# A change to a kernel

A Trainium2 kernel in raw Bass. Each change is traced through the code before it is run; then its result is given, and at the end why.

## The inputs

The reference program's inputs, by name, type and shape:

~~~text
L0_attn_x: float32 [2, 2048, 128]
L0_attn_w_q: float32 [128, 1024]
L0_attn_w_k: float32 [128, 1024]
L0_attn_w_v: float32 [128, 2048]
L0_attn_w_a: float32 [128, 16]
L0_attn_w_b: float32 [128, 16]
L0_attn_w_g: float32 [128, 2048]
L0_attn_w_out: float32 [2048, 128]
L0_attn_A_log: float32 [16]
L0_attn_dt_bias: float32 [16]
L0_attn_conv_q: float32 [1024, 4]
L0_attn_conv_k: float32 [1024, 4]
L0_attn_conv_v: float32 [2048, 4]
L0_attn_norm_w: float32 [128]
L0_ffn_wqkv: float32 [2, 128, 1536]
L0_ffn_q_scale: float32 [2, 64]
L0_ffn_k_scale: float32 [2, 64]
L0_ffn_wo: float32 [2, 512, 128]
L0_ffn_ln_g: float32 [2, 128]
L0_ffn_ln_b: float32 [2, 128]
L0_ffn_w1: float32 [2, 128, 682]
L0_ffn_b1: float32 [2, 682]
L0_ffn_w2: float32 [2, 341, 128]
L0_ffn_b2: float32 [2, 128]
L1_attn_time_maa_x: float32 [128]
L1_attn_time_maa: float32 [4, 1, 1, 128]
L1_attn_maa_w1: float32 [128, 128]
L1_attn_maa_w2: float32 [4, 32, 128]
L1_attn_decay_w1: float32 [64, 128]
L1_attn_decay_w2: float32 [64, 128]
L1_attn_aaa_w1: float32 [16, 128]
L1_attn_aaa_w2: float32 [16, 128]
L1_attn_kkk_w1: float32 [16, 128]
L1_attn_kkk_w2: float32 [16, 128]
L1_attn_gate_w1: float32 [128, 128]
L1_attn_gate_w2: float32 [128, 128]
L1_attn_ma_w1: float32 [16, 128]
L1_attn_ma_w2: float32 [16, 128]
L1_attn_mk_w1: float32 [16, 128]
L1_attn_mk_w2: float32 [16, 128]
L1_attn_time_decay: float32 [128]
L1_attn_time_faaaa: float32 [128]
L1_attn_time_aaaaa: float32 [128]
L1_attn_time_misc_a: float32 [128]
L1_attn_time_misc_k: float32 [128]
L1_attn_Wr: float32 [128, 128]
L1_attn_Wk: float32 [128, 128]
L1_attn_Wv: float32 [128, 128]
L1_attn_Wo: float32 [128, 128]
L1_attn_ln_w: float32 [128]
L1_attn_ln_b: float32 [128]
L1_ffn_wqkv: float32 [2, 128, 1536]
L1_ffn_q_scale: float32 [2, 64]
L1_ffn_k_scale: float32 [2, 64]
L1_ffn_wo: float32 [2, 512, 128]
L1_ffn_ln_g: float32 [2, 128]
L1_ffn_ln_b: float32 [2, 128]
L1_ffn_w1: float32 [2, 128, 682]
L1_ffn_b1: float32 [2, 682]
L1_ffn_w2: float32 [2, 341, 128]
L1_ffn_b2: float32 [2, 128]
~~~

## The kernel

This version passes the check below. Parts that the changes do not touch are left out, as marked.

~~~python
from contextlib import ExitStack, contextmanager
import numpy as np
import concourse.bass as bass
from concourse import mybir
F32 = mybir.dt.float32
ALU = mybir.AluOpType
ACT = mybir.ActivationFunctionType
AX_X = mybir.AxisListType.X
P = 128
B, T, D = 2, 2048, 128
NC = T // P
HALF = P // 2
# ... lines 13 to 38 left out
class Signal:
    def __init__(self, sem, per, primed=False):
        self.sem, self.per, self.primed = sem, per, primed
# ... lines 42 to 44 left out
    def now(self, turn, k=None):
        k = self.per - 1 if k is None else k
        return self.sem, turn * self.per + (self.per * self.primed + k + 1)
    def before(self, turn, k=None):
        assert self.primed
        k = self.per - 1 if k is None else k
        return self.sem, turn * self.per + (k + 1)
# ... lines 52 to 67 left out
        self.eng, self.sem, self.per, self.k, self.turn = eng, sem, per, 0, 0
# ... lines 69 to 76 left out
H, DK, DV, TAPS, G = 16, 64, 128, 4, 4
HG = H // G
QKV = 2 * H * DK + H * DV
PAD = TAPS - 1
# ... lines 81 to 110 left out
def gated_delta(nc, A, cst, xT, x1T, sems):
    names = ["w_q", "w_k", "w_v", "w_a", "w_b", "w_g", "w_out", "A_log", "dt_bias", "conv_q", "conv_k", "conv_v", "norm_w"]
    W = {n: A["L0_attn_" + n] for n in names}
    with ExitStack() as ctx:
        def sb(name, shape):
            return ctx.enter_context(nc.sbuf_tensor("gd_" + name, shape, F32))
# ... lines 117 to 123 left out
        S = sb("S", [P, H // 2, DV])
# ... lines 125 to 174 left out
        kT = sb("kT", [P, H // 2, P])
# ... lines 176 to 193 left out
        Tm, o, R = gV, decay, v
# ... lines 195 to 209 left out
        proj_mm, proj_out = sig("proj_mm", 12), sig("proj_out", 12)
# ... lines 211 to 213 left out
        kd_s = sig("k_decayed", G)
        gate_s = sig("gate_scaled", 1)
        kk_mm, nA_s = sig("kk_mm", G), sig("nA", G)
        kq_mm, PT_s = sig("kq_mm", G), sig("PT", G)
# ... lines 218 to 223 left out
        ks_mm, R_s = sig("ks_mm", G), sig("R", G)
        d_mm, dl_s = sig("d_mm", G), sig("delta", G)
        qs_mm, o1_s = sig("qs_mm", G), sig("o_state", G)
        pd_mm, o_s = sig("pd_mm", G), sig("o", G)
        s_mm, Sd_s, S_s = sig("s_mm", G), sig("S_decayed", G), sig("S", G, primed=True)
# ... lines 229 to 236 left out
        def bank(gi):
            return ps[gi][:].rearrange("p (h x) -> p h x", h=HG)
        def half(gi):
            return slice(64 * (gi % 2), 64 * (gi % 2) + 64)
        def pair(h):
            return (h // 8) * 4 + h % 4
        def even(t, h0, h1, s):
            return t[:, h0:h1].rearrange("p h (n two s) -> p h n two s", two=2, s=s)[:, :, :, 0, :]
        def diagonal(t, q):
            return t[BASE * q:BASE * (q + 1), :, BASE * q:BASE * (q + 1)]
        def of_group(gi, part):
            first = H * part + 8 * (gi // 2)
            return qk[:, first:first + 8].rearrange("p (k two) x -> p two k x", two=2)[:, gi % 2]
        def k_dec(gi):
            return of_group(gi, 0)
        with nc.Block() as block:
            @block.sync
            def _(sp):
                def turn(n):
                    sp.wait_ge(*nA_s.now(n))
                    for q in range(NB):
                        sp.dma_start(blocks_dram[q].rearrange("h k m -> k h m"), diagonal(nA, q)).then_inc(blk_out.sem, 16)
                    sp.wait_ge(*blk_out.now(n))
                    sp.dma_start(sysL.rearrange("p k m -> p (k m)"), blocks_dram.rearrange("q h k m -> (q h) (k m)")).then_inc(blk_in.sem, 16)
                    sp.wait_ge(*inv_s.now(n))
                    sp.dma_start(inverse_dram.rearrange("q h i j -> (q h) (i j)"), sysT.rearrange("p i j -> p (i j)")).then_inc(inv_out.sem, 16)
                    sp.wait_ge(*Tm_zero.now(n))
                    sp.wait_ge(*inv_out.now(n))
                    for q in range(NB):
                        sp.dma_start(diagonal(Tm, q), inverse_dram[q].rearrange("h i j -> i h j")).then_inc(T_in.sem, 16)
                with sp.Fori(0, B * NC) as n:
                    turn(n)
                sp.wait_ge(*T_in.now(B * NC - 1))
            @block.tensor
            def _(pe):
                w = lambda pair_: pe.wait_ge(*pair_)
                ident = cst[:, C_IDENT:C_IDENT + P]
                def project(n, i):
                    if 2 <= i < 4 or i >= 6:
                        w(proj_out.now(n, i - 2))
                    elif i >= 4:
                        w(t_out.now(n, i - 2))
                    for t in range(TAPS if i < 8 else 1):
                        ins = pe.matmul(ps[4 + i % 2][:], xwin[:, t:t + P] if i < 8 else xwin[:, PAD:PAD + P],
                                        taps[:, t, 512 * SLICE[i]:512 * (SLICE[i] + 1)] if i < 8 else w_g[:, 512 * (i - 8):512 * (i - 7)],
                                        start=(t == 0), stop=(t == TAPS - 1 or i >= 8))
                    ins.then_inc(proj_mm.sem, 1)
                def early(n):
                    w(win.now(n))
                    pe.matmul(ps[6][:, 0:2 * H], xwin[:, PAD:PAD + P], w_ab[:], start=True, stop=True).then_inc(ab_mm.sem, 1)
                    for i in range(4):
                        project(n, i)
                def turn_qk(n, part):
                    w((kn_s if part else qn_s).now(n))
                    for q in range(2):
                        m = 2 * (1 - part) + q
                        w(proj_out.now(n, 2 + q) if m < 2 else t_out.now(n, q))
                        for k in range(4):
                            first = H * part + 8 * q + 2 * k
                            ins = pe.transpose(ps[4 + q][:, P * k:P * (k + 1)], qk[:, first:first + 2].rearrange("p h x -> p (h x)"), ident)
                        ins.then_inc(t_mm.sem, 1)
                def k_products(n, part):
                    for g0 in range(0, G, 2):
                        w(t_out.now(n, 2 * (1 - part) + g0 // 2))
                        w(exp_s.now(n, g0 + 1) if part else nA_s.now(n, g0 + 1))
                        for k in range(HG):
                            for gi in (g0, g0 + 1):
                                at = pair(HG * gi + k)
                                ins = pe.matmul(bank(gi)[:, k], kT[half(gi), at], (kT if part else qT)[half(gi), at], start=True, stop=True)
                                if k == HG - 1:
                                    ins.then_inc((kk_mm if part else kq_mm).sem, 1)
                def decay_sums(n):
                    w(g_s.now(n))
                    pe.matmul(ps[6][:, 0:H], cst[:, C_UPTO:C_UPTO + P], g[:], start=True, stop=True)
                    pe.matmul(ps[6][:, H:2 * H], cst[:, C_ONES:C_ONES + P], g[:], start=True, stop=True).then_inc(c_mm.sem, 1)
                    for gi in range(G):
                        w(gV_s.now(n, gi)); w(yT_s.before(n, gi))
                        pe.matmul(ps[gi][:], cst[:, C_LATER:C_LATER + P], heads(gV, gi), start=True, stop=True).then_inc(log_mm.sem, 1)
                def turn_T(n, gi, level):
                    for k in range(HG):
                        ins = pe.transpose(ps[4 + gi][:, P * k:P * (k + 1)], Tm[:, HG * gi + k], ident)
                    ins.then_inc(x_mm.sem, 1)
                def late(n, b):
                    for i in range(5, 12):
# ... lines 321 to 336 stand in the diff
                            for gi in (g0, g0 + 1):
                                at = pair(HG * gi + k)
# ... lines 339 to 344 stand in the diff
                        turn_T(n, gi, 0)
                    for l, s in enumerate(LEVELS):
                        for gi in range(G):
                            w(Tl_s.now(n, G * (l - 1) + gi) if l else R_s.now(n, gi))
                            for k in range(HG):
                                h = HG * gi + k
                                if s == HALF:
                                    ins = pe.matmul(ps[gi][HALF:P, 64 * k:64 * (k + 1)], nA[:, h, HALF:P], Tm[:, h, 0:HALF], start=True, stop=True)
                                else:
                                    ins = pe.matmul(ps[gi][:, 64 * k:64 * (k + 1)], nA[:, h], even(Tm, h, h + 1, s)[:, 0], start=True, stop=True)
                            ins.then_inc(z_mm.sem, 1)
                        for gi in range(G):
                            w(z_s.now(n, G * l + gi)); w(x_s.now(n, G * l + gi))
                            for k in range(HG):
                                h = HG * gi + k
                                if s == HALF:
                                    ins = pe.matmul(ps[gi][0:HALF, 64 * k:64 * (k + 1)], Z[:, h], X[:, h, HALF:P], start=True, stop=True)
                                else:
                                    ins = pe.matmul(ps[gi][:, 64 * k:64 * (k + 1)], X[:, h], Z[:, h], start=True, stop=True)
                            ins.then_inc(tz_mm.sem, 1)
                        if s < HALF:
                            for gi in range(G):
                                w(Tl_s.now(n, G * l + gi))
                                turn_T(n, gi, l + 1)
                    for gi in range(G):
                        w(Tl_s.now(n, G * (NL - 1) + gi))
                        for k in range(HG):
                            h = HG * gi + k
                            ins = pe.matmul(bank(gi)[:, k], X[:, h], R[:, h], start=True, stop=True)
                        ins.then_inc(d_mm.sem, 1)
                    for gi in range(G):
                        w(dl_s.now(n, gi))
                        for k in range(HG):
                            h = HG * gi + k
                            ins = pe.matmul(bank(gi)[:, k], PT[:, h], delta[:, h], start=True, stop=True)
                        ins.then_inc(pd_mm.sem, 1)
                    for g0 in range(0, G, 2):
                        w(o_s.now(n, g0 + 1)); w(kd_s.now(n, g0 + 1))
                        for k in range(HG):
                            for gi in (g0, g0 + 1):
                                ins = pe.matmul(bank(gi)[half(gi), k], k_dec(gi)[:, k], delta[:, HG * gi + k], start=True, stop=True)
                                if k == HG - 1:
                                    ins.then_inc(s_mm.sem, 1)
                def turn_y(n):
                    for gi in range(G):
                        w(y_s.now(n, gi)); w(S_s.now(n, gi))
                        for k in range(HG):
                            ins = pe.transpose(bank(gi)[:, k], y[:, HG * gi + k], ident)
                        ins.then_inc(yt_mm.sem, 1)
                def output(n, groups):
                    for gi in groups:
                        w(yT_s.now(n, gi))
                        for k in range(HG):
                            h = HG * gi + k
                            ins = pe.matmul(ps[7][:, 0:P], w_out[:, h], yT[:, h], start=(h == 0), stop=(h == H - 1))
                    if G - 1 in groups:
                        ins.then_inc(out_mm.sem, 1)
                def mid(n):
                    turn_qk(n, 1)
                    decay_sums(n)
                    k_products(n, 1)
                    turn_qk(n, 0)
                    project(n, 4)
                    k_products(n, 0)
                def tail_and_mid(n):
                    turn_y(n)
                    output(n, range(0, G // 2))
                    turn_qk(n + 1, 1)
                    decay_sums(n + 1)
                    output(n, range(G // 2, G))
                    k_products(n + 1, 1)
                    turn_qk(n + 1, 0)
                    project(n + 1, 4)
                    k_products(n + 1, 0)
                with pe.Fori(0, B) as b:
                    early(b * NC)
                    mid(b * NC)
                    with pe.Fori(0, NC - 1) as c:
                        n = b * NC + c
                        late(n, b)
                        early(n + 1)
                        tail_and_mid(n)
                    late(b * NC + (NC - 1), b)
                    turn_y(b * NC + (NC - 1))
                    output(b * NC + (NC - 1), range(G))
            @block.scalar
            def _(act):
                yT_s.prime(act)
                w = lambda pair_: act.wait_ge(*pair_)
                def project(n, i):
                    w(proj_mm.now(n, i))
                    src = ps[4 + i % 2][:]
                    if i < 4:
                        dst = qk[:, 8 * SLICE[i]:8 * (SLICE[i] + 1)].rearrange("p (k two) x -> p two k x", two=2)
                        src = src.rearrange("p (two k x) -> p two k x", two=2, k=4)
                    else:
                        dst = (v[:, 4 * (i - 4):4 * (i - 3)] if i < 8 else gate[:, 4 * (i - 8):4 * (i - 7)]).rearrange("p h x -> p (h x)")
                    act.activation(dst, src, ACT.Silu).then_inc(proj_out.sem, 1)
                def early(n):
                    w(abs_s.now(n))
                    act.activation(e_ab[:], e_ab[:], ACT.Exp, scale=-1.0).then_inc(e_ab_s.sem, 1)
                    for i in range(4):
                        project(n, i)
                def copy_qk(n, part):
                    for q in range(2):
                        w(t_mm.now(n, 2 * (1 - part) + q))
                        dst = (kT if part else qT)[:, 4 * q:4 * q + 4]
                        act.activation(dst.rearrange("p h x -> p (h x)"), ps[4 + q][:], ACT.Copy).then_inc(t_out.sem, 1)
                def mid(n):
                    copy_qk(n, 1)
                    w(c_mm.now(n)); w(S_s.before(n))
                    act.activation(e_c[:], ps[6][:, 0:2 * H], ACT.Exp).then_inc(c_s.sem, 1)
                    for gi in range(G):
                        w(log_mm.now(n, gi))
                        act.activation(heads(decay, gi).rearrange("p h x -> p (h x)"), ps[gi][:], ACT.Exp).then_inc(exp_s.sem, 1)
                    copy_qk(n, 0)
                def late(n):
# ... lines 462 to 468 stand in the diff
                        ins.then_inc(o1_s.sem, 1)
                    for l in range(NL):
                        for gi in range(G):
                            w(x_mm.now(n, G * l + gi))
                            act.activation(heads(X, gi).rearrange("p h x -> p (h x)"), ps[4 + gi][:], ACT.Copy).then_inc(x_s.sem, 1)
                    for gi in range(G):
                        for k in range(HG):
                            h = HG * gi + k
                            st = S[half(gi), pair(h)]
                            ins = act.activation(st, st, ACT.Copy, scale=e_c[half(gi), H + h:H + h + 1])
                        ins.then_inc(Sd_s.sem, 1)
                    for gi in range(G):
                        w(o_s.now(n, gi))
                        for k in range(HG):
                            h = HG * gi + k
                            ins = act.activation(squares[:, h], o[:, h], ACT.Square, scale=DV ** -0.5, accum_out=tmp[4][:, h:h + 1])
                        ins.then_inc(osq_s.sem, 1)
                def tail(n):
                    for gi in range(G):
                        w(yt_mm.now(n, gi))
                        act.activation(heads(yT, gi).rearrange("p h x -> p (h x)"), ps[gi][:], ACT.Copy).then_inc(yT_s.sem, 1)
                with act.Fori(0, B) as b:
                    early(b * NC)
                    mid(b * NC)
                    with act.Fori(0, NC - 1) as c:
                        n = b * NC + c
                        late(n)
                        early(n + 1)
                        tail(n)
                        mid(n + 1)
                    late(b * NC + (NC - 1))
                    tail(b * NC + (NC - 1))
            @block.vector
            def _(dve):
                for s in (S_s, out_s):
                    s.prime(dve)
                w = lambda pair_: dve.wait_ge(*pair_)
                ca, cn, ci = Chain(dve, chain_a, 19), Chain(dve, chain_n, 2), Chain(dve, chain_i, 2 * BASE - 2)
                def early(n):
                    ca.start(n)
                    w(ab_mm.now(n))
                    ca.link(dve.tensor_tensor(ab[:], ps[6][:, 0:2 * H], dtb[:], ALU.add))
                    dve.tensor_copy(e_ab[:, H:2 * H], ab[:, H:2 * H])
                    dve.scalar_tensor_tensor(e_ab[:, 0:H], ab[:, 0:H], -1.0, ab[:, 0:H], ALU.mult, ALU.max).then_inc(abs_s.sem, 1)
                def decays(n):
                    w(e_ab_s.now(n))
                    a, t0, t1, t2, t3 = e_ab[:, 0:H], *(t[:] for t in tmp[:4])
                    ca.link(dve.tensor_scalar(t0, a, 2.0, None, ALU.add))
                    ca.link(dve.reciprocal(t0, t0))
                    ca.link(dve.tensor_tensor(t1, a, t0, ALU.mult))
                    ca.link(dve.tensor_tensor(t2, t1, t1, ALU.mult))
                    ca.link(dve.tensor_scalar(t3, t2, 1.0 / 15, None, ALU.mult))
                    for m in (13, 11, 9, 7, 5, 3):
                        ca.link(dve.scalar_tensor_tensor(t3, t3, 1.0 / m, t2, ALU.add, ALU.mult))
                    ca.link(dve.scalar_tensor_tensor(t3, t3, 1.0, t1, ALU.add, ALU.mult))
                    ca.link(dve.tensor_scalar(t0, ab[:, 0:H], 0.0, None, ALU.max))
                    ca.link(dve.scalar_tensor_tensor(t0, t3, 2.0, t0, ALU.mult, ALU.add))
                    ca.link(dve.tensor_tensor(t0, t0, neg_rate[:], ALU.mult))
                    dve.tensor_scalar(g[:], t0, DECAY_FLOOR, None, ALU.max).then_inc(g_s.sem, 1)
                    ca.link(dve.tensor_scalar(t1, e_ab[:, H:2 * H], 1.0, None, ALU.add))
                    ca.link(dve.reciprocal(t2, t1))
                    ca.link(dve.tensor_scalar(n_beta[:], t2, -2.0, None, ALU.mult))
                    dve.tensor_scalar(beta[:], t2, 2.0, None, ALU.mult).then_inc(ab_out.sem, 1)
                    ca.end()
                def square_sums(n, i):
                    w(sq_s.now(n, i))
                    part = slice(0, H) if i else slice(H, 2 * H)
                    cn.link(dve.tensor_reduce(sq_sum[:, part], scratch[:].rearrange("p h (two x) -> p (h two) x", two=2)[:, part], AX_X, ALU.add))
                    if i:
                        dve.tensor_scalar(sq_sum[:, part], sq_sum[:, part], 1e-6, float(DK), ALU.add, ALU.mult).then_inc(ss_s.sem, 1)
                    else:
                        dve.tensor_scalar(sq_sum[:, part], sq_sum[:, part], 1e-6, None, ALU.add).then_inc(ss_s.sem, 1)
                def normed(n, i):
                    w(rn_s.now(n, i))
                    part = slice(0, H) if i else slice(H, 2 * H)
                    dve.tensor_tensor(qk[:, part], qk[:, part], r_norm[:, part].unsqueeze(2).to_broadcast([P, H, DK]), ALU.mult).then_inc((qn_s if i else kn_s).sem, 1)
                def norms_and_decays(n):
                    cn.start(n)
                    square_sums(n, 0)
                    decays(n)
# ... lines 549 to 552 left out
                def mid(n):
# ... lines 554 to 556 left out
                    for gi in range(G):
                        w(kk_mm.now(n, gi)); w(dec_s.now(n, gi))
                        for k in range(HG):
                            h = HG * gi + k
                            ins = dve.scalar_tensor_tensor(nA[:, h], bank(gi)[:, k], n_beta[:, h:h + 1], decay[:, h], ALU.mult, ALU.mult)
                        ins.then_inc(nA_s.sem, 1)
                    for gi in range(G):
                        w(kq_mm.now(n, gi))
                        dve.tensor_tensor(heads(PT, gi), bank(gi), heads(decay, gi), ALU.mult).then_inc(PT_s.sem, 1)
# ... lines 566 to 581 left out
                def late(n):
                    inverse(n)
                    for gi in range(G):
                        w(ks_mm.now(n, gi)); w(proj_out.now(n, 7)); w(nec_s.now(n))
                        for k in range(HG):
                            h = HG * gi + k
                            ins = dve.scalar_tensor_tensor(R[:, h], bank(gi)[:, k], n_ec[:, h:h + 1], v[:, h], ALU.mult, ALU.add)
# ... lines 589 to 602 left out
                    for gi in range(G):
                        w(d_mm.now(n, gi))
                        bb = heads(beta, gi).unsqueeze(2).to_broadcast([P, HG, DV])
                        dve.tensor_tensor(heads(delta, gi), bank(gi), bb, ALU.mult).then_inc(dl_s.sem, 1)
                    for gi in range(G):
                        w(pd_mm.now(n, gi)); w(o1_s.now(n, gi))
                        dve.tensor_tensor(heads(o, gi), bank(gi), heads(o, gi), ALU.add).then_inc(o_s.sem, 1)
                    for gi in range(G):
                        w(s_mm.now(n, gi)); w(Sd_s.now(n, gi))
                        st = S[half(gi), pair(HG * gi):pair(HG * gi) + HG]
                        dve.tensor_tensor(st, bank(gi)[half(gi)], st, ALU.add).then_inc(S_s.sem, 1)
# ... lines 614 to 629 left out
                with dve.Fori(0, B) as b:
                    w(S_s.before(b * NC))
                    dve.memset(S[:], 0.0).then_inc(zeroed, 1)
# ... lines 633 to 647 left out
            def _(pool):
# ... lines 649 to 651 left out
                def squares_of(n, i):
                    first = 0 if i else H
                    w(proj_out.now(n, 2 * i + 1))
# ... lines 655 to 675 left out
                def late(n):
                    w(t_mm.now(n)); w(dec_s.now(n))
                    for gi in range(G):
                        pool.tensor_tensor(k_dec(gi), of_group(gi, 1),
                                           heads(decay, gi)[:, :, P - 1:P].to_broadcast([P, HG, DK]), ALU.mult).then_inc(kd_s.sem, 1)
                    w(proj_out.now(n))
# ... lines 682 to 700 left out
AH, AD, WIN = 8, 64, 64
# ... lines 702 to 723 left out
def rope_table():
    f = np.float32
    half = np.arange(0, AD, 2, dtype=f)
    inv = f(1.0) / np.power(f(10000.0), half / f(AD)).astype(f)
# ... lines 728 to 730 left out
    base = (half + f(0.4 * AD)) / f(1.4 * AD)
# ... lines 732 to 742 left out
class LocalAttention:
    def __init__(self, nc, sems):
# ... lines 745 to 754 left out
        self.kT, self.qT, self.v = sig("kT", 1, True), sig("qT", 1, True), sig("v", 2, True)
# ... lines 756 to 771 left out
    def prime(self, eng, name):
# ... lines 773 to 775 left out
        elif name == "scalar":
            self.kT.prime(eng)
# ... lines 778 to 788 left out
class AttentionTiles:
    def __init__(self, nc, ctx, pre):
        def sb(name, shape):
            return [ctx.enter_context(nc.sbuf_tensor(f"{pre}{name}{i}", shape, F32)) for i in range(2)]
# ... lines 793 to 797 left out
        self.qT, self.kT = sb("qT", [P, AH // 2, P]), sb("kT", [P, AH // 2, KEYS])
# ... lines 799 to 802 left out
        self.mhalf = ctx.enter_context(nc.sbuf_tensor(pre + "mhalf", [P, AH], F32))
# ... lines 804 to 809 left out
    def clear_halos(self, eng):
        for b in range(2):
            eng.memset(self.vs[b][0:WIN, :, 0:AD], 0.0)
            eng.memset(self.kT[b][:, :, 0:WIN], 0.0)
# ... lines 814 to 826 left out
def ffn_block(nc, A, cst, pre, xo, xa, sems, norm_of, norm_tag, pads):
    la = LocalAttention(nc, sems)
    W = {n: A[pre + n] for n in ("wqkv", "scales", "wo", "w1", "second", "vectors")}
    with ExitStack() as ctx:
        def sb(name, shape):
            return ctx.enter_context(nc.sbuf_tensor(pre + "sb_" + name, shape, F32))
# ... lines 833 to 890 left out
    def __init__(self, sem, per, primed=False):
        self.sem, self.per, self.ahead = sem, per, 2 * per * primed
# ... lines 893 to 895 left out
    def now(self, tile, k=None):
        k = self.per - 1 if k is None else k
        return self.sem, tile * self.per + (self.ahead + k + 1)
# ... lines 899 to 902 left out
def attention_layer(nc, cst, xin, xout, la, tiles, masks, rope, wqkv, wo, ps, layer, beside):
    turn0 = layer * NC
    hT, sq, t1, t2, v, vs, ss, r, sf = (tiles.hT, tiles.sq, tiles.t1, tiles.t2, tiles.v, tiles.vs, tiles.ss, tiles.r, tiles.sf)
    qT, kT, s, pT, mx, nb, rs, o, oT, mhalf = (tiles.qT, tiles.kT, tiles.s, tiles.pT, tiles.mx, tiles.nb, tiles.rs, tiles.o, tiles.oT, tiles.mhalf)
# ... lines 907 to 910 left out
    half = lambda i: slice(64 * i, 64 * i + 64)
    at = lambda b, c, shift=0: bass.ds(c * P + (b * (PAD + T) + PAD - shift), P)
# ... lines 913 to 925 left out
    with nc.Block() as block:
# ... lines 927 to 952 left out
        def _(pe):
            w = lambda x: pe.wait_ge(*x)
            def project_k(b, c):
# ... lines 956 to 958 left out
                w(la.h.now(t)); w(la.kT.ago(t, 1))
# ... lines 960 to 987 left out
            def scores(b, c):
# ... lines 989 to 991 left out
                w(la.kT.now(t)); w(la.qT.now(t))
                w(la.masked.ago(t, 1))
                for k in range(4):
                    for i in range(2):
                        for wd in range(2):
                            rows = half(wd) if k or i or wd else slice(0, P)
                            ins = pe.matmul(ps_s[i][rows, P * k:P * (k + 1)], qT[b][half(i), k, rows],
                                            kT[b][half(i), k, WIN * wd:WIN * wd + P], start=True, stop=True)
# ... lines 1000 to 1009 left out
            def values(b, c, i):
# ... lines 1011 to 1014 left out
                for k in range(4):
                    for wd in range(2):
                        ins = pe.matmul(gathered(i)[half(wd), k], pT[b][:, i, k, half(wd)], (v if wd else vs)[b][:, 2 * k + i], start=True, stop=True)
# ... lines 1018 to 1049 left out
        def _(act):
            w = lambda x: act.wait_ge(*x)
            def shifted(b, c):
# ... lines 1053 to 1055 left out
                act.activation(hT[b][0:64], xin[0:64, at(b, c)], ACT.Copy)
                act.activation(hT[b][64:128], xin[64:128, at(b, c, 1)], ACT.Copy).then_inc(la.h.sem, 1)
# ... lines 1058 to 1072 left out
            def copy_k(b, c):
# ... lines 1074 to 1077 left out
                act.activation(kT[b][:, :, WIN:KEYS], ps_k[:].rearrange("p (h x) -> p h x", h=4), ACT.Copy).then_inc(la.kT.sem, 1)
# ... lines 1079 to 1121 left out
        def _(dve):
# ... lines 1123 to 1177 left out
            def keep_k(b, c):
                if outside(c):
                    return
                dve.tensor_copy(kT[b][:, :, 0:WIN], kT[b][:, :, P:P + WIN]).then_inc(la.kh.sem, 1)
# ... lines 1182 to 1196 left out
            def residual(b, c):
# ... lines 1198 to 1200 left out
                dve.tensor_tensor(xout[:, at(b, c)], ps_o[:, 0:P], xin[:, at(b, c)], ALU.add).then_inc(la.xo.sem, 1)
# ... lines 1202 to 1213 left out
FW = 512
def feed_forward(nc, cst, xin, xout, la, w1, w2, vecs, L, layer, pre, beside):
    turn0 = layer * (T // FW)
    with ExitStack() as ctx:
        def sb(name, shape):
            return [ctx.enter_context(nc.sbuf_tensor(f"{pre}f_{name}{i}", shape, F32)) for i in range(2)]
# ... lines 1220 to 1224 left out
        at = lambda b, c, shift=0: slice(c * FW + (b * (PAD + T) + PAD - shift), (c + 1) * FW + (b * (PAD + T) + PAD - shift))
        with nc.Block() as block:
# ... lines 1227 to 1241 left out
            def _(pe):
                w = lambda x: pe.wait_ge(*x)
                pe.wait_ge(la.f_loaded, (layer + 1) * (16 * 3))
                for c in range(T // FW):
# ... lines 1246 to 1259 left out
                    for b in range(2):
                        w(la.f_hn.now(n, b))
                        for k, (lo, hi) in enumerate(HID_CUTS):
                            if k == 1:
                                w(la.f_xo.before(n, b))
# ... lines 1265 to 1274 left out
            def _(act):
                w = lambda x: act.wait_ge(*x)
                act.wait_ge(la.f_loaded, (layer + 1) * (16 * 3))
                for c in range(T // FW):
                    n = turn0 + c
                    for b in range(2):
                        w(la.f_a_mm.before(n, 3 * b + 2))
                        act.activation(h[b][0:64], xin[0:64, at(b, c)], ACT.Copy)
                        act.activation(h[b][64:128], xin[64:128, at(b, c, 1)], ACT.Copy).then_inc(la.f_h.sem, 1)
# ... lines 1284 to 1291 left out
            def _(dve):
                w = lambda x: dve.wait_ge(*x)
                dve.wait_ge(la.f_loaded, (layer + 1) * (16 * 3))
                for c in range(T // FW):
# ... lines 1296 to 1313 left out
                    for b in range(2):
                        w(la.f_out.now(n, b))
                        dve.scalar_tensor_tensor(xout[:, at(b, c)], L[b][2][:], vecs[:, 2:3], xin[:, at(b, c)], ALU.add, ALU.add).then_inc(la.f_xo.sem, 1)
                    if c == 1:
                        beside.vector_late(dve)
def post_norm(nc, cst, terms, dst, sems, tag, also, pads, beside):
    n = B * (T // FW)
    with ExitStack() as ctx:
        def sb(name, shape):
            return [ctx.enter_context(nc.sbuf_tensor(f"{tag}{name}{i}", shape, F32)) for i in range(n)]
        x, sq = sb("x", [P, FW]), sb("sq", [P, FW])
        var, rstd = sb("var", [P, FW // P]), sb("rstd", [P, FW // P])
        mhalf = ctx.enter_context(nc.sbuf_tensor(tag + "mhalf", [P, FW // P], F32))
        ps = [ctx.enter_context(nc.psum_tensor(f"{tag}ps{i}", [P, 512], F32)) for i in range(n)]
        ones, ident = cst[:, C_ONES:C_ONES + P], cst[:, C_IDENT:C_IDENT + P]
        at = lambda i: slice(FW * (i // B) + (i % B) * (PAD + T) + PAD, FW * (i // B + 1) + (i % B) * (PAD + T) + PAD)
# ... lines 1330 to 1332 left out
        with nc.Block() as block:
# ... lines 1334 to 1353 left out
            def _(act):
# ... lines 1355 to 1358 left out
                if also is not None:
                    for i in range(n):
                        act.wait_ge(done, i + 1)
                        act.activation(also[:, at(i)], dst[:, at(i)], ACT.Copy)
# ... lines 1363 to 1374 left out
            def _(dve):
                beside.vector(dve)
                for i in range(n):
                    if len(terms) == 2:
                        dve.tensor_tensor(x[i][:], terms[0][:, at(i)], terms[1][:, at(i)], ALU.add).then_inc(summed, 1)
                    else:
                        dve.tensor_copy(x[i][:], terms[0][:, at(i)]).then_inc(summed, 1)
# ... lines 1382 to 1388 left out
                for i in range(n):
                    dve.wait_ge(spread, i + 1)
                    dve.tensor_tensor(dst[:, at(i)], ps[i][:], x[i][:], ALU.mult).then_inc(done, 1)
RH, RS = 16, 8
# ... lines 1393 to 1396 left out
CB = T // CS
# ... lines 1398 to 1415 left out
def wkv_weights(inputs):
# ... lines 1417 to 1420 left out
    for m, at, n in ((HW, 0, "decay_w1"), (HW, 64, "aaa_w1"), (HW, 96, "ma_w1"), (HK, 0, "kkk_w1"), (HK, 32, "mk_w1")):
        stage[at:at + len(W[n]), m] = W[n]
    for m, at, n in ((0, 0, "decay_w2"), (1, 64, "aaa_w2"), (1, 96, "ma_w2"), (2, 0, "kkk_w2"), (2, 32, "mk_w2")):
        low2[at:at + len(W[n]), m] = W[n]
# ... lines 1425 to 1428 left out
def wkv_mixer(nc, A, cst, xin, xout, spare, weights):
    with ExitStack() as ctx:
        def sb(name, shape):
            return ctx.enter_context(nc.sbuf_tensor("wkv_" + name, shape, F32))
# ... lines 1433 to 1441 left out
        with ExitStack() as c2:
            S = c2.enter_context(nc.sbuf_tensor("wkv_S", [P, B, 2 * RS, CB], F32))
            with phase_semaphores(nc) as s2:
                wkv_steps(nc, A, cst, xp, fA, fB, fK, vT, cum, S, s2)
            with phase_semaphores(nc) as s3:
                wkv_outputs(nc, cst, xin, xout, xp, fA, fK, vT, gT, bon, S, WoT, lnv, s3)
def wkv_factors(nc, weights, cst, xin, xp, fA, fB, fK, vT, gT, bon, cum, sems):
    FT = FW // CB
    with ExitStack() as ctx:
        def sb(name, shape):
            return ctx.enter_context(nc.sbuf_tensor("wf_" + name, shape, F32))
# ... lines 1453 to 1504 left out
        with nc.Block() as block:
            @block.tensor
            def _(pe):
                w = lambda s: pe.wait_ge(*s)
                for c in range(T // FW):
                    for b in range(2):
                        w(mix_s.now(c, b)); w(outB.before(c, b))
                        pe.matmul(L[b][0][:], wT[:, MAA], mix[b][:], start=True, stop=True).then_inc(mix_mm.sem, 1)
                    for b in range(2):
                        w(lo_s.now(c, b)); w(bon_s.before(c, b))
# ... lines 1515 to 1588 left out
            def _(dve):
# ... lines 1590 to 1592 left out
                for c in range(T // FW):
                    for b in range(2):
                        w(outQ.before(c, b))
# ... lines 1596 to 1681 left out
def wkv_steps(nc, A, cst, xp, fA, fB, fK, vT, cum, S, sems):
    with ExitStack() as ctx:
        def sb(name, shape):
            return ctx.enter_context(nc.sbuf_tensor("ws_" + name, shape, F32))
# ... lines 1686 to 1701 left out
        at = lambda t: slice(CB * t, CB * (t + 1))
        rows = lambda t, b, n, s: t[:, b, at(s)].unsqueeze(1).to_broadcast([P, n, CB])
        with nc.Block() as block:
# ... lines 1705 to 1709 left out
            def _(pool):
                for b in range(B):
                    pool.memset(S[:, b, 0:RS], 0.0).then_inc(started, 1)
                for s in range(CS):
                    pool.wait_ge(vk_s, 2 * s + 2)
                    for b in range(B):
# ... lines 1716 to 1718 left out
                        pool.tensor_tensor(S[:, b, 0:RS], S[:, b, 0:RS], vk[:, :, b], ALU.add).then_inc(d_s, 1)
            @block.tensor
            def _(pe):
                def spread_v(s):
                    for i in range(RS):
                        if s and i % 4 == 0:
                            pe.wait_ge(vk_s, 2 * (s - 1) + i // 4 + 1)
                        ins = pe.matmul(ps_v[i // 4][:, i % 4], sel[:, W_VSEL + P * i:W_VSEL + P * (i + 1)], v4[:, :, at(s)], start=True, stop=True)
# ... lines 1727 to 1751 left out
            def _(act):
                for b in range(B):
                    act.activation(e_end[:, b], cum[b][:, 8 * CB:9 * CB], ACT.Exp, scale=-KAPPA).then_inc(ends, 1)
                for s in range(CS):
                    act.wait_ge(y_mm, s + 1)
                    act.activation(xp[:, :, at(s)], ps_y[:, 0], ACT.Copy)
                    act.activation(a4[:, :, at(s)], ps_y[:, 1], ACT.Copy).then_inc(y_s, 1)
            @block.vector
            def _(dve):
                def prod_q(s):
                    if s:
                        dve.wait_ge(y_mm, s)
                    for b in range(B):
                        dve.tensor_tensor(pq[:, b], S[:, b], rows(xp, b, 2 * RS, s), ALU.mult).then_inc(q_s, 1)
                dve.wait_ge(heads_in, 16)
                for b in range(B):
                    dve.tensor_copy(S[:, b, RS:2 * RS], sel[:, W_EYE:W_EYE + RS].unsqueeze(2).to_broadcast([P, RS, CB])).then_inc(started, 1)
                dve.wait_ge(started, 4)
                for s in range(CS):
                    for b in range(B):
                        if s:
                            dve.wait_ge(c_s, 2 * (s - 1) + b + 1)
                        dve.tensor_tensor(pa[b][:], S[:, b], rows(a4, b, 2 * RS, s), ALU.mult).then_inc(a_s, 1)
                    if s:
                        prod_q(s - 1)
                    for i in range(2):
# ... lines 1778 to 1780 left out
                        dve.tensor_tensor(vk[:, 4 * i:4 * i + 4], ps_v[i][:], k4[:, :, at(s)].unsqueeze(1).to_broadcast([P, 4, B, CB]), ALU.mult).then_inc(vk_s, 1)
# ... lines 1782 to 1784 left out
                    for b in range(B):
                        dve.wait_ge(u_s, 2 * s + b + 1); dve.wait_ge(d_s, 2 * s + b + 1)
                        dve.tensor_tensor(S[:, b], S[:, b], ub[b][:], ALU.add).then_inc(c_s, 1)
                dve.wait_ge(c_s, 2 * CS)
                prod_q(CS - 1)
                for b in range(B):
                    dve.wait_ge(ends, b + 1)
                    dve.tensor_tensor(S[:, b], S[:, b], e_end[:, b].unsqueeze(1).to_broadcast([P, 2 * RS, CB]), ALU.mult)
def wkv_outputs(nc, cst, xin, xout, xp, fA, fK, vT, gT, bon, S, WoT, lnv, sems):
    with ExitStack() as ctx:
        def sb(name, shape):
            return ctx.enter_context(nc.sbuf_tensor("wo_" + name, shape, F32))
# ... lines 1797 to 1823 left out
        with nc.Block() as block:
            @block.vector
            def _(dve):
                def spread_M(k, b):
# ... lines 1828 to 1830 left out
                    src = S[:, b, RS:2 * RS, chunks(k)].rearrange("p j c -> p c j").unsqueeze(2).to_broadcast([P, BLK, RH, RS])
# ... lines 1832 to 1876 left out
            def _(pe):
# ... lines 1878 to 1886 left out
                def advance(k, j):
# ... lines 1888 to 1891 left out
                    pe.matmul(out, ident, S[:, :, 0:RS, c], start=True, stop=False)
# ... lines 1893 to 2025 left out
def build(nc, A, out):
    with ExitStack() as ctx:
        cst = ctx.enter_context(nc.sbuf_tensor("cst", [P, C_END], F32))
        def activations(name):
            return ctx.enter_context(nc.sbuf_tensor(name, [P, B, PAD + T], F32))
# ... lines 2031 to 2061 left out
    arrays.update(constants=constant_table(), rope=rope_table(), masks=mask_table(), wkv_constants=wkv_table())
    arrays.update(wkv_weights=np.ascontiguousarray(wkv_weights(inputs)))
# ... lines 2064 to 2071 left out
~~~

## The check

Each version is built for the chip and then run in the instruction-level simulator with its race detector on. The run must end, and the outputs must be finite and agree with the reference within bounds. A version can fail by a data race, a semaphore race, a deadlock, NaN or inf, wrong values, a read of memory that it has not written, or a refusal by the build. The simulator fills memory that was never written with NaN and refuses most reads of bytes that still belong to an earlier tile.

## Change 1, to the kernel above

~~~diff
--- before.py
+++ after.py
@@ -321,16 +321,8 @@
                         project(n, i)
                     pe.wait_ge(zeroed, b + 1)
                     for g0 in range(0, G, 2):
-                        w(PT_s.now(n, g0 + 1)); w(S_s.before(n, g0 + 1))
-                        for k in range(HG):
-                            for gi in (g0, g0 + 1):
-                                at = pair(HG * gi + k)
-                                ins = pe.matmul(bank(gi)[:, k], kT[half(gi), at], S[half(gi), at], start=True, stop=True)
-                                if k == HG - 1:
-                                    ins.then_inc(ks_mm.sem, 1)
-                    for g0 in range(0, G, 2):
                         if g0 == 0:
-                            w(proj_out.now(n, 11))
+                            w(proj_out.now(n, 11)); w(S_s.before(n))
                         else:
                             w(c_s.now(n)); w(out_s.before(n))
                         for k in range(HG):
@@ -339,6 +331,14 @@
                                 ins = pe.matmul(ps[4 + gi][:, P * k:P * (k + 1)], qT[half(gi), at], S[half(gi), at], start=True, stop=True)
                                 if k == HG - 1:
                                     ins.then_inc(qs_mm.sem, 1)
+                    for g0 in range(0, G, 2):
+                        w(PT_s.now(n, g0 + 1))
+                        for k in range(HG):
+                            for gi in (g0, g0 + 1):
+                                at = pair(HG * gi + k)
+                                ins = pe.matmul(bank(gi)[:, k], kT[half(gi), at], S[half(gi), at], start=True, stop=True)
+                                if k == HG - 1:
+                                    ins.then_inc(ks_mm.sem, 1)
                     w(T_in.now(n))
                     for gi in range(G):
                         w(o1_s.now(n, gi))
@@ -462,7 +462,7 @@
                     for i in range(4, 12):
                         project(n, i)
                     for gi in range(G):
-                        w(qs_mm.now(n, gi)); w(kd_s.now(n, gi))
+                        w(qs_mm.now(n, gi)); w(kd_s.now(n, gi)); w(PT_s.now(n, gi))
                         for k in range(HG):
                             h = HG * gi + k
                             ins = act.activation(o[:, h], ps[4 + gi][:, P * k:P * (k + 1)], ACT.Copy, scale=e_c[:, h:h + 1])
~~~

### Trace

1. Hunks in order.
 - PE `late`, first part: the `kT`·`S` loop (`ks_mm`, banks `ps[0..3]`) leaves its place ahead of the `qT`·`S` loop (`qs_mm`, banks `ps[4..7]`), and `w(S_s.before(n))` joins the g0 == 0 branch of the latter.
 - PE `late`, second part: the `ks_mm` loop reappears after the `qs_mm` loop, waiting on `PT_s.now(n, g0 + 1)` only.
 - ACT `late`: the wait before the writes to `o` gains `PT_s.now(n, gi)`.

2. Semaphore numbers for the state. `S_s` has per = 4 and is primed, so `before(n)` is 4n+4 and `now(n-1)` is 4(n-1)+8 = 4n+4. At n = 0 the prime supplies 4; at n = 1 the wait is 8; at n = 31 it is 128, the value after tile 30. The old second trip, `before(n, 3)`, gave the same 4n+4. The new wait stands before both loops on the same queue, so all four pair groups of `S` are ready for qs and ks. `pe.wait_ge(zeroed, b + 1)` stays above both, which covers the memset at n = 0 and n = 16.

3. Banks written by qs without the earlier `PT_s` wait. For g0 = 0 the targets are `ps[4]` and `ps[5]`, last filled by projections 10 and 11 (`4 + i % 2`); `proj_out.now(n, 11)` says that ACT has read them. For g0 = 2 the targets are `ps[6]`, whose sums ACT reads into `e_c` before `c_s`, and `ps[7]`, held by `out_s.before(n)`. PT itself reads `bank(gi)`, which is `ps[0..3]`, not these. DVE's `ab` read of `ps[6]` lies behind `g_s`, which `decay_sums` awaited.

4. Does qs read a finished `qT`? `k_products(n, 0)` on PE has already waited for `t_out.now(n, 0)` and `t_out.now(n, 1)`, both halves of `qT`. `kT` was likewise awaited in `k_products(n, 1)`. Closed.

5. Banks written by ks. `ps[0]` and `ps[1]` hold the kq products until DVE's `PT` instruction reads them; the loop waits for `PT_s` at 4n+2, then 4n+4 for `ps[2]` and `ps[3]`. No other bank user intervenes between kq and ks. ACT may be copying out of `ps[4..7]` meanwhile, which are different banks.

6. `Tm, o, R = gV, decay, v` makes `o` the same bytes as `decay`. PT reads `heads(decay, gi)`, and ACT writes `o[:, h]` for the same four heads. Formerly `qs_mm` followed ks on PE and ks had waited for PT, so `qs_mm` implied that PT was done. Now qs may finish first: is the overwrite exposed? ACT waits for `PT_s` at 4n+gi+1, incremented by exactly the PT instruction that reads heads 4gi to 4gi+3. At gi = 0 that is 4n+1, at gi = 3 it is 4n+4.

7. Another reader of `decay`: nA for group gi signals `nA_s`; PE waits for `nA_s.now(n, g0 + 1)` before kq, and PT waits for `kq_mm`, so `PT_s` implies nA through waits alone. The Pool read of column P-1 is held by `kd_s.now(n, gi)`, retained.

8. Can the added ACT wait close a cycle? PT needs `kq_mm`, which needs `t_out` from ACT's `copy_qk(n, 0)`, at the end of ACT's `mid(n)`, ahead of `late(n)`. DVE issues PT in its `mid(n)`, with no printed wait on `o1_s` before it. PE reaches `w(o1_s.now(n, gi))` only after issuing ks, and ks needs the same PT. No circle appears for n = 0, 16 or 31.

9. Who overwrites `S` while the later ks reads it? ACT's `act.activation(st, st, ACT.Copy, ...)` runs after its `x_mm` waits; each `x_mm` increment follows ks on PE, and the Trainium skill's TensorE page states that matmuls complete in program order. So ks is finished. The DVE addition waits for `s_mm`, later still.

10. Consumers: DVE's R waits for `ks_mm.now(n, gi)`, increments still in order gi = 0, 1, 2, 3. The z matmuls reuse `ps[gi]` after `R_s`. The X transposes reuse `ps[4+gi]` after `o1_s`. The hidden lines 589 to 602 and 682 to 700 could use `qs_mm` as evidence for ks; nothing printed does so.

11. Row-tile neighbours: the last qs writes `ps[7]`, the first ks writes `ps[0]`, and the last ks writes `ps[3]` before a transpose into `ps[4]`. These two seams share no bank.

12. Forecast: the riskiest access is ACT's write to `o` over `decay` ahead of ks; `w(PT_s.now(n, gi))` closes it, and the moved state wait holds both loops. A pass is expected.

Verdict before the run: it passes the check (chance of passing: 94 in 100).

### Result

The version passed the check. It also gave the right result on a Trainium2 chip.

## Why change 1 passed

A near version failed with a data race:

~~~text
RaceCondition: Single-core race (core 0)
WRITE(gd_decay) without proper synchronization with prior op READ(gd_decay) which is DVE instruction #78, but this WRITE is only synchronized with DVE instructions through #77.
Prior Instruction I-1937 : DVE TensorTensor wait:S[gd_kq_mm]>=R[DVE_tmp_1906] out=[dt.float32@gd_scratch_set:[[2048, 128], [1, 512]]] in=[dt.float32@gd_ps0_set:[[512, 128], [1, 512]], dt.float32@gd_decay_set:[[2048, 128], [1, 512]]] op=AluOpType.mult  update:S[gd_PT]++1
[cut]
~~~

From that version to this one:

~~~diff
--- before.py
+++ after.py
@@ -463,5 +463,5 @@
                         project(n, i)
                     for gi in range(G):
-                        w(qs_mm.now(n, gi)); w(kd_s.now(n, gi))
+                        w(qs_mm.now(n, gi)); w(kd_s.now(n, gi)); w(PT_s.now(n, gi))
                         for k in range(HG):
                             h = HG * gi + k
~~~

The weak point is `o`, which is the same memory as `decay` (`Tm, o, R = gV, decay, v`). ACT's `late` writes `o[:, h]` while DVE's `mid` reads `heads(decay, gi)` to form `PT`. In the kernel before the change, PE ran the `ks_mm` loop behind `PT_s.now(n, g0 + 1)` and the `qs_mm` loop after it, so `qs_mm` implied that the `PT` multiplies had finished reading `decay`.

The change puts qs first, and `qs_mm` no longer carries that. The added `w(PT_s.now(n, gi))` restores the order directly: it asks for 4n+gi+1, the increment of the very `PT` instruction that reads those four heads.

The near version lacks only this wait. Its message names a DVE TensorTensor that waits on `gd_kq_mm`, reads `gd_ps0_set` and `gd_decay_set` and updates `gd_PT`: the group-0 `PT` multiply. The write to `gd_decay` was ordered through DVE #77 but not #78. The printed part of the message does not name the writer; likely it is ACT's group-0 `activation(o[:, h], ...)`.

The rule, from the message and the code: a write over aliased bytes must be ordered behind every earlier reader of them on another engine, here by waits that cover each. The chip run gave the right result too; the near version on a chip is not run.

The trace in hindsight. The forecast was right, and step 6 decided it: it found the alias, saw that `qs_mm` had lost its implied order, and matched 4n+1 to 4n+4 to the `PT` increments. Step 7 covers the earlier `nA` readers. The numbers of step 2 recount: `before(n)` and `now(n-1)` both give 4n+4, and 128 at n = 31. Step 4 gives wrong indices: with part = 0, `2 * (1 - part) + g0 // 2` is 2 and then 3, so `k_products(n, 0)` waits for `t_out.now(n, 2)` and `t_out.now(n, 3)`, the halves of `qT`, while 0 and 1 are the halves of `kT`, awaited in `k_products(n, 1)`. Its conclusion, that `qT` is finished, still holds.

Step 8 found no printed wait on `o1_s` ahead of `PT`, with part of DVE's `mid` left out, and step 10 left open whether hidden lines use `qs_mm` as evidence for ks. The passing run shows neither a cycle nor a race from them.

To carry over. When two matmul loops on PE swap places, list what each loop's completion semaphore implied through the waits of the loop formerly ahead of it, and check that every consumer that overwrites an aliased buffer, as ACT does with `o` over `decay`, is still ordered behind every reader, by its own wait or through other waits.
